# A change to a kernel

A Trainium2 kernel in Tile. Each change is traced through the code before it is run; then its result is given, and at the end why.

## The kernel

This version passes the check below. Parts that the changes do not touch are left out, as marked.

~~~python
from contextlib import ExitStack
import concourse.bass as bass
import concourse.tile as tile
from concourse import mybir
from concourse._compat import with_exitstack
from concourse.masks import make_identity
F32 = mybir.dt.float32
AF = mybir.ActivationFunctionType
ALU = mybir.AluOpType
AX = mybir.AxisListType
PSUM = bass.MemoryType.PSUM
P = 128
# ... lines 13 to 18 stand in the diff
    ctx: ExitStack,
    tc: tile.TileContext,
    x: bass.AP,
    W_in: bass.AP,
    conv_w: bass.AP,
    conv_b: bass.AP,
    dt_bias: bass.AP,
    A_log: bass.AP,
    D: bass.AP,
    gate_w: bass.AP,
    W_out: bass.AP,
    block_w: bass.AP,
    final_w: bass.AP,
    ffn_w: bass.AP,
    router_w: bass.AP,
    sw1: bass.AP,
    sb1: bass.AP,
    sw2: bass.AP,
    sb2: bass.AP,
    ew1: bass.AP,
    eb1: bass.AP,
    ew2: bass.AP,
    eb2: bass.AP,
    c: bass.AP,
    wmod: bass.AP,
    out: bass.AP,
):
    nc = tc.nc
    B, L, DM = x.shape
    NL, _, NPROJ = W_in.shape
    DI = W_out.shape[1]
    NH = D.shape[1]
    E, _, FH = ew1.shape
    NC = L // Q
    NB = DI // P
    NX = NB + 2
    KT = conv_w.shape[2]
    HB = P // HD
# ... lines 57 to 62 stand in the diff
    norm = ctx.enter_context(tc.tile_pool(name="norm", bufs=2))
    cT = const.tile([P, B], F32, name="cT")
    wm = const.tile([P, 6 * DM], F32, name="wm")
    bw = const.tile([P, NL], F32, name="bw")
    gw = const.tile([P, NL, NB], F32, name="gw")
    cw = const.tile([P, NL, NX, KT], F32, name="cw")
    cbias = const.tile([P, NL, NX], F32, name="cbias")
    dtb = const.tile([P, NL, NH], F32, name="dtb")
    negA = const.tile([P, NL, NH], F32, name="negA")
    Dch = const.tile([P, NL, NB], F32, name="Dch")
    fw = const.tile([P, DM], F32, name="fw")
    nw = const.tile([P, 1], F32, name="nw")
    hs = {}
    with nc.allow_non_contiguous_dma(reason="small parameters, laid out once"):
        nc.scalar.dma_start(cT, c.rearrange("b d -> d b"))
        nc.scalar.dma_start(wm, wmod)
        nc.gpsimd.dma_start(bw, block_w.rearrange("l p -> p l"))
        nc.gpsimd.dma_start(cw, conv_w.rearrange("l (k p) t -> p l k t", p=P))
        nc.gpsimd.dma_start(cbias, conv_b.rearrange("l (k p) -> p l k", p=P))
    ident = const.tile([P, P], F32, name="ident")
    make_identity(nc, ident)
    ones = const.tile([P, P], F32, name="ones")
    nc.gpsimd.memset(ones, 1.0)
    upto = const.tile([P, P], F32, name="upto")
# ... lines 87 to 92 stand in the diff
    nc.scalar.activation(sc, cT, AF.Silu)
    scb = const.tile([P, B, P], F32, name="scb")
    nc.vector.tensor_copy(scb, sc.unsqueeze(2).to_broadcast([P, B, P]))
    with nc.allow_non_contiguous_dma(reason="small parameters, laid out once"):
        nc.gpsimd.dma_start(
            dtb.rearrange("p l h -> p (l h)"),
# ... lines 99 to 110 left out
        nc.gpsimd.dma_start(fw, final_w.partition_broadcast(P))
        nc.gpsimd.dma_start(nw, ffn_w.unsqueeze(1))
    def step(gen):
        return gen is not None and next(gen, gen) is not gen
    def finish(gen):
        while step(gen):
            pass
# ... lines 118 to 123 stand in the diff
        rs = small.tile([P, NC], F32, tag="rs", name=f"rs{name}")
        for s in range(NC):
            nc.vector.bn_stats(st[:, s, :], xt[:, s, :])
        for s in range(NC):
            nc.vector.bn_aggr(mv[:, s, :], st[:, s, :])
        yield
        rsqrt(rs, mv[:, :, 1], 1.0, 1e-5)
        yield
        for s in range(NC):
            nc.vector.tensor_scalar(
                ht[:, s, :], xt[:, s, :], mv[:, s, 0:1], rs[:, s : s + 1], ALU.subtract, ALU.mult
            )
        nc.vector.tensor_mul(ht, ht, scale.unsqueeze(1).to_broadcast([P, NC, DM]))
        nc.vector.tensor_add(ht, ht, shift.unsqueeze(1).to_broadcast([P, NC, DM]))
        yield
# ... lines 139 to 147 stand in the diff
        yield
        hn = norm.tile([P, NC, DM], F32, tag="hn", name=f"hn{name}")
        for s in range(NC):
            nc.scalar.activation(hn[:, s, :], ht[:, s, :], AF.Copy, scale=rs[:, s : s + 1])
        for _ in range(rest):
            yield
        pt = bank(f"pt{name}")
        for s in range(NC):
            nc.tensor.transpose(pt[:, s * P : (s + 1) * P], hn[:, s, :], ident)
        hT = pool.tile([P, L], F32, tag="hT", name=f"hT{name}")
# ... lines 158 to 181 stand in the diff
        Wi, Wo, dg = {}, {}, {}
        hT, sz, xbc, px, pz = {}, {}, {}, {}, {}
        vs, us, rr, ww, dts, aa, pcs, cums, edec, dtd, crow, ecum = ({} for _ in range(12))
        dV, Ms, xTs, xds, xes, pg, py, st, gs, sqs, po = ({} for _ in range(11))
        def load_weights(l):
            Wi[l] = wp.tile([P, NPROJ], F32, tag="Wi", name=f"Wi{l}")
            nc.sync.dma_start(Wi[l], W_in[l])
            Wo[l] = wp.tile([P, NB, DM], F32, tag="Wo", name=f"Wo{l}")
            nc.sync.dma_start(Wo[l], W_out[l].rearrange("(k p) m -> p k m", p=P))
        def scale_weights(l):
            dg[l] = wp.tile([P, NB, P], F32, tag="dg", name=f"dg{l}")
            for k in range(NB):
# ... lines 194 to 205 stand in the diff
            hs[b] = ht
            yield from layernorm_mod(xt, md[:, 1, :], md[:, 0, :], ht, f"A{b}")
            yield from rms_transposed(b, 1e-5, bw[:, 0:1], f"A{b}", pbank, htp)
            hT[b] = hTs.pop(b)
        def renorm(u):
            l, b = divmod(u, B)
            yield from rms_transposed(b, 1e-5, bw[:, l + 1 : l + 2], f"_{u}", pbank, htp, NC - 2)
            hT[u + B] = hTs.pop(b)
        def project_x(v, k):
            l = v // B
            px[v, k] = pbank(f"px{v}_{k}")
            c0 = DI + k * P
            nc.tensor.matmul(px[v, k][:, :L], Wi[l][:, c0 : c0 + P], hT[v], start=True, stop=True)
        def project_z(v):
            l = v // B
            for k in range(NB):
                pz[v, k] = pbank(f"pz{v}_{k}")
                nc.tensor.matmul(pz[v, k][:, :L], Wi[l][:, k * P : (k + 1) * P], hT[v], start=True, stop=True)
        def conv_first(v, k):
# ... lines 225 to 227 left out
            nc.scalar.activation(
# ... lines 229 to 231 left out
                bias=cbias[:, l, k : k + 1],
                scale=cw[:, l, k, KT - 1 : KT],
# ... lines 234 to 244 left out
        def silu(v):
            sz[v] = szp.tile([P, NB, L], F32, tag="sz", name=f"sz{v}")
            for k in range(NB):
                nc.scalar.activation(sz[v][:, k, :], pz.pop((v, k))[:, :L], AF.Silu)
            nc.scalar.activation(xbc[v], xbc[v], AF.Silu)
        def project_dt(v):
            l = v // B
            g, bi = divmod(v, GROUP)
            pp = pbank(f"pdt{v}")
            for s in range(NC):
                nc.tensor.matmul(
                    pp[:, s * NH : (s + 1) * NH], hT[v][:, s * P : (s + 1) * P], Wi[l][:, DT0:], start=True, stop=True
                )
            if bi == 0:
                vs[g] = grp.tile([P, GROUP, n], F32, tag="v", name=f"v{g}")
            nc.vector.tensor_add(
                vs[g][:, bi, :].rearrange("p (s h) -> p s h", h=NH),
                pp[:, :n].rearrange("p (s h) -> p s h", h=NH),
# ... lines 263 to 269 stand in the diff
            m = GROUP * n
# ... lines 271 to 278 stand in the diff
            nc.vector.tensor_mul(r, q[:, 1, :], rec)
            nc.vector.tensor_mul(q[:, 2, :], q[:, 1, :], rec)
            nc.vector.scalar_tensor_tensor(w, q[:, 2, :], 0.25, r, ALU.mult, ALU.mult)
        def softplus_c(g):
            m = GROUP * n
            w = ww[g]
            u = pbank(f"spc{g}")[:, :m]
            nc.vector.tensor_scalar(u, w, 1.0 / 15, 1.0 / 13, ALU.mult, ALU.add)
            nc.vector.tensor_mul(u, u, w)
            for k in range(5, 2, -1):
                to = us[g] if k == 3 else u
                nc.vector.scalar_tensor_tensor(to, u, 1.0 / (2 * k + 1), w, ALU.add, ALU.mult)
        def softplus_d(g):
            l = g * GROUP // B
            m = GROUP * n
            r, w, v = rr.pop(g), ww.pop(g), vs.pop(g).rearrange("p g n -> p (g n)")
            u = pbank(f"spd{g}")[:, :m]
# ... lines 296 to 315 left out
        def sums_b(g):
            m = GROUP * n
            pc = pcs.pop(g)
            cums[g] = grp.tile([P, m], F32, tag="cum", name=f"cum{g}")
# ... lines 320 to 335 left out
        def decay_rows(i):
            u, s, g, h0 = where(i)
            dV[i] = df.tile([P, NH, Q], F32, tag="dV", name=f"dV{i}")
# ... lines 339 to 353 left out
        def decay_mask(i):
            nc.gpsimd.affine_select(
                out=dV[i],
                in_=dV[i],
                pattern=[[0, NH], [1, Q]],
                compare_op=ALU.is_ge,
                fill=-200.0,
                base=0,
                channel_multiplier=-1,
# ... lines 363 to 368 left out
        def transposes(i):
# ... lines 370 to 372 left out
            pt = psX.tile([P, 512], F32, tag="x", name=f"ptx{i}")
            for k in range(w // P):
                nc.tensor.transpose(pt[:, k * P : (k + 1) * P], xbc[u][:, k, t], ident)
            xTs[i] = w3.tile([P, DI + P], F32, tag="xT", name=f"xT{i}")
            nc.scalar.copy(xTs[i][:, :w], pt[:, :w])
        def weigh(i):
            u, s, g, h0 = where(i)
            xv = xTs[i][:, :DI].rearrange("p (h d) -> p h d", d=HD)
            xds[i] = w3.tile([P, NH, HD], F32, tag="xd", name=f"xd{i}")
            nc.gpsimd.tensor_mul(xds[i], xv, dts[g][:, h0 : h0 + NH].unsqueeze(2).to_broadcast([P, NH, HD]))
            if s < NC - 1:
                xes[i] = wk.tile([P, NH, HD], F32, tag="xe", name=f"xe{i}")
                nc.gpsimd.tensor_mul(
                    xes[i], xv, dtd[g][:, h0 : h0 + NH].unsqueeze(2).to_broadcast([P, NH, HD])
                )
        def gram(i):
            u, s, g, h0 = where(i)
            t = item_slice(i)
# ... lines 391 to 398 stand in the diff
            py[i] = psY.tile([P, 2 * NB, Q], F32, tag="y", name=f"py{i}")
            if s:
                for k in range(NB):
                    nc.tensor.matmul(
                        py[i][:, k, :],
                        st[i - 1][:, k * P : (k + 1) * P],
                        xbc[u][:, NB + 1, t],
# ... lines 406 to 409 left out
            if s < NC - 1:
                nc.tensor.matmul(
                    py[i][:, NB:, :],
                    xTs[i][:, DI:],
                    xes.pop(i).rearrange("p h d -> p (h d)"),
                    start=(s == 0),
                    stop=True,
                    skip_group_check=True,
                )
            xTs.pop(i)
        def state_decay(i):
# ... lines 421 to 427 stand in the diff
                    st[i - 1].rearrange("p (h d) -> p h d", d=HD),
                    edec[g][:, 1, h0 : h0 + NH].unsqueeze(2).to_broadcast([P, NH, HD]),
                )
        def state_next(i):
            u, s, g, h0 = where(i)
            if s:
                nc.vector.tensor_mul(py[i][:, :NB, :], py[i][:, :NB, :], ecum[u][:, :, s - 1, :])
            if s == NC - 1:
                return
            new = py[i][:, NB:, :].rearrange("p k q -> p (k q)")
            if s == 0:
                nc.scalar.copy(st[i], new)
            else:
                nc.vector.tensor_add(st[i], st[i], new)
        def chunk_out(i):
            u, s, g, h0 = where(i)
            l = u // B
            t = item_slice(i)
            xd, M = xds.pop(i), Ms.pop(i)
            for k in range(NB):
# ... lines 448 to 455 left out
                for j in range(HB):
                    h = k * HB + j
                    nc.tensor.matmul(
                        py[i][j * HD : (j + 1) * HD, k, :],
                        xd[:, h, :],
                        M[:, h, :],
                        start=False,
                        stop=True,
                        skip_group_check=True,
# ... lines 465 to 471 stand in the diff
            nc.scalar.activation(sqs[i], gs[i], AF.Square)
        def project_out(i):
            l = i // NC // B
            g, sq = gs.pop(i), sqs.pop(i)
            pp = psO.tile([P, 512], F32, tag="o", name=f"po{i}")
            for k in range(NB):
                nc.tensor.matmul(pp[:, DM : DM + 1], sq[:, k, :], ones[:, 0:1], start=(k == 0), stop=(k == NB - 1))
            for k in range(NB):
                nc.tensor.matmul(pp[:, :DM], g[:, k, :], Wo[l][:, k, :], start=(k == 0), stop=(k == NB - 1))
            po[i] = pp
        def out_scale(i):
            rs = small.tile([P, 1], F32, tag="rg", name=f"rg{i}")
            nc.vector.tensor_scalar(rs, po[i][:, DM : DM + 1], 1.0 / DI, 1e-5, ALU.mult, ALU.add)
            nc.gpsimd.tensor_tensor(rs, rs, mhalf[:, 0:1], ALU.pow)
            po[i] = po[i], rs
        def out_add(i):
            pp, rs = po.pop(i)
            b, s = i // NC % B, i % NC
            nc.vector.scalar_tensor_tensor(hs[b][:, s, :], pp[:, :DM], rs, hs[b][:, s, :], ALU.mult, ALU.add)
        def item(i):
            return 0 <= i < NI
        def unit(v):
            return 0 <= v < U
        def group_stages(p, stages):
            for stage, late in stages:
                q, r = divmod(p - late, NC)
                if r == 0 and unit(q) and q % GROUP == GROUP - 1:
                    stage(q // GROUP)
        actx.enter_context(tc.manual_schedule())
# ... lines 501 to 506 stand in the diff
            if (p + 2 * NC) % (NC * B) == 0 and unit(p // NC + 2):
                load_weights((p // NC + 2) // B)
            if p % (NC * B) == NC and unit(v):
                scale_weights(v // B)
            if p == NC:
                nc.scalar.activation(negA, negA, AF.Exp)
                nc.scalar.mul(negA, negA, -1.0)
            if (p + EARLY) % NC == 0 and 0 <= (p + EARLY) // NC < B:
                gens[(p + EARLY) // NC] = enter((p + EARLY) // NC)
            if t % NC == 3 and unit(t // NC - 1) and t // NC - 1 + B < U:
                gens[t // NC - 1 + B] = renorm(t // NC - 1)
# ... lines 518 to 553 left out
            if unit(vc):
                conv_tap(vc, jc, 2)
                conv_tap(vc, jc, 3)
                px.pop((vc, jc))
            for key in list(gens):
                if not step(gens[key]):
                    del gens[key]
            if j == 1 and unit(v):
                project_dt(v)
            group_stages(p, ((softplus_a, 2), (softplus_b, 3), (softplus_c, 5), (softplus_d, 6), (sums_b, 7)))
            if unit(v):
                project_x(v, j)
                conv_first(v, j)
            if j == 0 and unit(v - 1):
# ... lines 568 to 726 stand in the diff
    "L0_attn_conv_w",
    "L0_attn_conv_b",
    "L0_attn_dt_bias",
    "L0_attn_A_log",
    "L0_attn_D",
# ... lines 732 to 748 left out
def kernel(**inputs):
# ... lines 750 to 756 left out
    for name in _INS:
        a = _np.ascontiguousarray(inputs[name])
        arrays[f"in_{name}_dram"] = a
        args.append(
            nc.dram_tensor(f"in_{name}_dram", a.shape, _mybir.dt.from_np(a.dtype), kind="ExternalInput").ap()
        )
    shape = inputs["L0_attn_x"].shape
    args.append(nc.dram_tensor("out_0_dram", shape, _mybir.dt.float32, kind="ExternalOutput").ap())
# ... lines 765 to 768 left out
~~~

## The check

Each version is built for the chip and then run in the instruction-level simulator with its race detector on. The run must end, and the outputs must be finite and agree with the reference within bounds. A version can fail by a data race, a semaphore race, a deadlock, NaN or inf, wrong values, a read of memory that it has not written, or a refusal by the build. The simulator fills memory that was never written with NaN and refuses most reads of bytes that still belong to an earlier tile. Tile gives a tile its slot at its first write; tiles of one tag take their slots in the order in which the code first writes them, while other ready work may be reordered; a deadlock over slots is found when the kernel is built. The race detector takes semaphore waits and drains, with what follows from them, as order. Queue order serves between TensorE's matmuls and transposes, except in the row-tile case below; on another engine it does not order a compute instruction's write after an earlier compute instruction's read, whatever the distance. It also counts as data races, when nothing orders them, two engines on one PSUM bank and 32-partition quadrant, reads included; two matmuls from different row tiles of one tiling mode into one bank and quadrant; and two Pool instructions in which different Q7 cores both read or both write the same 16 partitions, the cores being counted from each operand's start partition. A wait on an engine's compute instruction covers its earlier compute instructions. Most reads of SBUF or PSUM bytes last written under another tensor's name are refused, padding included.

## Change 1, to the kernel above

~~~diff
--- before.py
+++ after.py
@@ -13,6 +13,7 @@
 Q = 128
 HD = 32
 GROUP = 2
+TT = 256
 LEAD = 4
 @with_exitstack
 def adaln_mamba_moe(
@@ -57,6 +58,10 @@
     FK = FH // P
     DT0 = NPROJ - NH
     E1 = E + 1
+    T = B * L
+    ER = T
+    NT = (2 * T + E * (TT - 1)) // TT
+    RW = DM + 2
     const = ctx.enter_context(tc.tile_pool(name="const", bufs=1))
     stay = ctx.enter_context(tc.tile_pool(name="stay", bufs=B))
     small = ctx.enter_context(tc.tile_pool(name="small", bufs=4))
@@ -87,6 +92,7 @@
     nc.gpsimd.affine_select(
         out=upto, in_=ones, pattern=[[1, P]], compare_op=ALU.is_ge, fill=0.0, base=0, channel_multiplier=-1
     )
+    unread = const.tile([P, DM], F32, name="unread")
     mhalf = const.tile([P, NC], F32, name="mhalf")
     nc.gpsimd.memset(mhalf, -0.5)
     sc = const.tile([P, B], F32, name="sc")
@@ -118,6 +124,9 @@
     def rsqrt(dst, src, scale, eps):
         nc.gpsimd.tensor_scalar(dst, src, scale, eps, ALU.mult, ALU.add)
         nc.gpsimd.tensor_tensor(dst, dst, mhalf[:, : dst.shape[1]], ALU.pow)
+    def squares(ht, ss):
+        for s in range(NC):
+            nc.scalar.activation(unread, ht[:, s, :], AF.Square, accum_out=ss[:, s : s + 1])
     def layernorm_mod(xt, scale, shift, ht, name):
         st = small.tile([P, NC, 6], F32, tag="st", name=f"st{name}")
         mv = small.tile([P, NC, 2], F32, tag="mv", name=f"mv{name}")
@@ -139,9 +148,7 @@
     def rms_transposed(b, eps, wcol, name, bank, pool, rest=1):
         ht = hs[b]
         ss = small.tile([P, NC], F32, tag="ss", name=f"ss{name}")
-        sq = norm.tile([P, NC, DM], F32, tag="hn", name=f"sqh{name}")
-        for s in range(NC):
-            nc.scalar.activation(sq[:, s, :], ht[:, s, :], AF.Square, accum_out=ss[:, s : s + 1])
+        squares(ht, ss)
         yield
         rs = small.tile([P, NC], F32, tag="rs", name=f"rr{name}")
         rsqrt(rs, ss, 1.0 / DM, eps)
@@ -158,24 +165,194 @@
         nc.scalar.activation(hT, pt[:, :L], AF.Copy, scale=wcol)
         hTs[b] = hT
     hTs = {}
+    fp = ctx.enter_context(tc.tile_pool(name="fp", bufs=1))
+    fx = ctx.enter_context(tc.tile_pool(name="fx", bufs=B))
+    frow = ctx.enter_context(tc.tile_pool(name="frow", bufs=3))
+    f1 = ctx.enter_context(tc.tile_pool(name="f1", bufs=1))
+    f2 = ctx.enter_context(tc.tile_pool(name="f2", bufs=2))
+    lists = ctx.enter_context(tc.tile_pool(name="lists", bufs=1, space=bass.MemoryType.DRAM))
+    rwT = fp.tile([P, E], F32, name="rwT")
+    b1 = fp.tile([P, E1, FK], F32, name="b1")
+    between = fp.tile([1, 1], F32, name="between")
+    b2 = fp.tile([E1, DM], F32, name="b2")
+    w1s = fp.tile([P, FH], F32, name="w1s")
+    w2s = fp.tile([P, FK, DM], F32, name="w2s")
+    rank = fp.tile([P, E], F32, name="rank")
+    below = fp.tile([P, P], F32, name="below")
+    base = fp.tile([P, NC, E], F32, name="base")
+    tok = fp.tile([P, NC], F32, name="tok")
+    blank = fp.tile([P, 2, RW], F32, name="blank")
+    taken = [fp.tile([P, E], F32, name="cum0")]
+    xg = lists.tile([E * ER + TT, RW], F32, name="xg")
+    yg = lists.tile([2 * T + TT, DM], F32, name="yg")
+    def prepare_experts():
+        with nc.allow_non_contiguous_dma(reason="small parameters, laid out once"):
+            nc.sync.dma_start(rwT, router_w.rearrange("e d -> d e"))
+            nc.sync.dma_start(b1[:, :E, :], eb1.rearrange("e (k p) -> p e k", p=P))
+            nc.sync.dma_start(b1[:, E, :], sb1.rearrange("(k p) -> p k", p=P))
+        nc.sync.dma_start(b2[:E, :], eb2)
+        nc.sync.dma_start(b2[E:, :], sb2.unsqueeze(0))
+        nc.sync.dma_start(w1s, sw1)
+        nc.sync.dma_start(w2s, sw2.rearrange("(k p) o -> p k o", p=P))
+        for e in range(E):
+            nc.gpsimd.memset(rank[:, e : e + 1], float(E - e))
+            nc.gpsimd.memset(base[:, :, e], float(e * ER))
+        nc.gpsimd.memset(taken[0], 0.0)
+        nc.gpsimd.memset(blank, 0.0)
+        exact = dict(allow_small_or_imprecise_dtypes=True)
+        yield
+        nc.gpsimd.tensor_sub(below, upto, ident)
+        nc.gpsimd.iota(tok, pattern=[[1, NC]], base=0, channel_multiplier=NC, **exact)
+        nc.gpsimd.iota(blank[:, :, DM + 1], pattern=[[1, 2]], base=2 * T, channel_multiplier=2, **exact)
+        for e in range(E + 1):
+            yield
+            n = ER if e < E else TT
+            nc.sync.dma_start(
+                xg[e * ER : e * ER + n, :].rearrange("(n p s) w -> p n (s w)", p=P, s=2),
+                blank.rearrange("p s w -> p (s w)").unsqueeze(1).to_broadcast([P, n // TT, 2 * RW]),
+            )
+        yield
+    gbs, xs, shared_in, scatters, late = {}, {}, {}, [], {}
+    def rejoin(b):
+        pm = pbank(f"pmF{b}")
+        nc.tensor.matmul(pm[:, : 4 * DM], scb[:, b, :], wm[:, 2 * DM :], start=True, stop=True)
+        pv = pm[:, : 4 * DM].rearrange("p (k d) -> p k d", d=DM)
+        gates = pv[:, 0:4:3, :]
+        yield
+        h = hs[b]
+        md = norm.tile([P, 2, DM], F32, tag="md", name=f"mdF{b}")
+        mag = f1.tile([P, 2, DM], F32, tag="mag", name=f"mag{b}")
+        sgn = f1.tile([P, 2, DM], F32, tag="sgn", name=f"sgn{b}")
+        nc.scalar.activation(mag, gates, AF.Abs)
+        nc.scalar.copy(md[:, 0, :], pv[:, 1, :])
+        nc.scalar.activation(md[:, 1, :], pv[:, 2, :], AF.Copy, bias=1.0)
+        ss = small.tile([P, NC], F32, tag="ss", name=f"ssF{b}")
+        squares(h, ss)
+        yield
+        nc.vector.tensor_scalar(sgn, gates, 0.0, 2.0, ALU.is_ge, ALU.mult)
+        nc.vector.tensor_scalar_max(mag, mag, 0.25)
+        gb = fx.tile([P, DM], F32, tag="gb", name=f"gb{b}")
+        gbs[b] = gb
+        ga = f1.tile([P, DM], F32, tag="ga", name=f"ga{b}")
+        nc.vector.scalar_tensor_tensor(ga, sgn[:, 0, :], -1.0, mag[:, 0, :], ALU.add, ALU.mult)
+        nc.vector.scalar_tensor_tensor(gb, sgn[:, 1, :], -1.0, mag[:, 1, :], ALU.add, ALU.mult)
+        nc.vector.tensor_mul(ga, ga, fw)
+        rs = small.tile([P, NC], F32, tag="rs", name=f"rrF{b}")
+        rsqrt(rs, ss, 1.0 / DM, 1e-5)
+        yield
+        for s in range(NC):
+            nc.vector.scalar_tensor_tensor(h[:, s, :], h[:, s, :], rs[:, s : s + 1], ga, ALU.mult, ALU.mult)
+        nc.vector.tensor_add(xs[b], xs[b], h)
+        yield from layernorm_mod(xs[b], md[:, 1, :], md[:, 0, :], h, f"F{b}")
+        ss = small.tile([P, NC], F32, tag="ss", name=f"ssG{b}")
+        squares(h, ss)
+        yield
+        rs = small.tile([P, NC], F32, tag="rs", name=f"rrG{b}")
+        rsqrt(rs, ss, 1.0 / DM, 1e-8)
+        yield
+        while len(scatters) > 2 * NC * 2:
+            scatter(*scatters.pop(0))
+        rows = [frow.tile([P, NC, RW], F32, tag=f"row{c}", name=f"row{c}_{b}") for c in range(2)]
+        for s in range(NC):
+            nc.scalar.activation(rows[0][:, s, :DM], h[:, s, :], AF.Copy, scale=rs[:, s : s + 1])
+        yield
+        pt = pbank(f"ptF{b}")
+        for s in range(NC):
+            nc.tensor.transpose(pt[:, s * P : (s + 1) * P], rows[0][:, s, :DM], ident)
+        nc.vector.tensor_copy(rows[1][:, :, :DM], rows[0][:, :, :DM])
+        yield
+        hT = h.rearrange("p s d -> p (s d)")
+        nc.scalar.activation(hT, pt[:, :L], AF.Copy, scale=nw)
+        yield
+        pr = pbank(f"pr{b}")
+        for s in range(NC):
+            nc.tensor.matmul(pr[:, s * E : (s + 1) * E], hT[:, s * P : (s + 1) * P], rwT, start=True, stop=True)
+        yield
+        def t3(tag):
+            return f2.tile([P, NC, E], F32, tag=tag, name=f"{tag}{b}")
+        def t2(tag):
+            return f2.tile([P, NC], F32, tag=tag, name=f"{tag}{b}")
+        def wide(col):
+            return col.unsqueeze(2).to_broadcast([P, NC, E])
+        p = t3("prob")
+        nc.scalar.activation(p.rearrange("p s e -> p (s e)"), pr[:, : NC * E], AF.Exp, scale=-1.0)
+        yield
+        rk = rank.unsqueeze(1).to_broadcast([P, NC, E])
+        nc.vector.tensor_scalar_add(p, p, 1.0)
+        nc.vector.reciprocal(p, p)
+        def first_largest(src, n):
+            m, r, oh = t2(f"m{n}"), t2(f"r{n}"), t3(f"oh{n}")
+            nc.vector.tensor_reduce(m, src, AX.X, ALU.max)
+            nc.vector.tensor_tensor(oh, src, wide(m), ALU.is_equal)
+            nc.vector.tensor_mul(oh, oh, rk)
+            nc.vector.tensor_reduce(r, oh, AX.X, ALU.max)
+            nc.vector.tensor_tensor(oh, oh, wide(r), ALU.is_equal)
+            return m, oh
+        m1, oh1 = first_largest(p, 1)
+        rest = t3("rest")
+        nc.vector.scalar_tensor_tensor(rest, oh1, -2.0, p, ALU.mult, ALU.add)
+        m2, oh2 = first_largest(rest, 2)
+        mx, before = t3("mx"), t3("before")
+        nc.vector.tensor_add(mx, oh1, oh2)
+        nc.vector.tensor_copy(before[:, 0, :], taken[b])
+        for s in range(1, NC):
+            nc.vector.tensor_add(before[:, s, :], before[:, s - 1, :], mx[:, s - 1, :])
+        taken.append(fp.tile([P, E], F32, name=f"cum{b + 1}"))
+        nc.vector.tensor_add(taken[b + 1], before[:, NC - 1, :], mx[:, NC - 1, :])
+        yield
+        den = t2("den")
+        nc.vector.scalar_tensor_tensor(den, m1, 1e-6, m2, ALU.add, ALU.add)
+        nc.vector.reciprocal(den, den)
+        cm = fx.tile([P, NC, E1], F32, tag="cm", name=f"cm{b}")
+        nc.vector.memset(cm[:, :, E:], 1.0)
+        nc.vector.tensor_mul(p, mx, p)
+        nc.vector.tensor_mul(cm[:, :, :E], p, wide(den))
+        for c, m in enumerate((m1, m2)):
+            nc.vector.tensor_mul(rows[c][:, :, DM], m, den)
+            nc.vector.tensor_scalar_add(rows[c][:, :, DM + 1], tok, float(c * T + b * L))
+        pp = pbank(f"pos{b}")
+        n = NC * E
+        nc.tensor.matmul(pp[:, :n], below, mx.rearrange("p s e -> p (s e)"), start=True, stop=False)
+        nc.tensor.matmul(pp[:, :n], ones, before.rearrange("p s e -> p (s e)"), start=False, stop=True)
+        yield
+        pos = t3("pos")
+        nc.vector.tensor_add(pos, pp[:, :n].rearrange("p (s e) -> p s e", e=E), base)
+        for c, oh in enumerate((oh1, oh2)):
+            at = t2(f"at{c}")
+            nc.vector.tensor_mul(oh, oh, pos)
+            nc.vector.tensor_reduce(at, oh, AX.X, ALU.add)
+            ix = frow.tile([P, NC], mybir.dt.uint32, tag=f"ix{c}", name=f"ix{c}_{b}")
+            nc.vector.tensor_copy(ix, at)
+            for s in range(NC):
+                scatters.append((xg, rows[c][:, s, :], ix[:, s : s + 1], "rows"))
+        shared_in[b] = hT, cm
+        yield
+    def scatter(to, of, ix, group):
+        nc.gpsimd.memset(between, 0.0)
+        i = nc.gpsimd.indirect_dma_start(
+            out=to, out_offset=bass.IndirectOffsetOnAxis(ap=ix, axis=0), in_=of, in_offset=None
+        )
+        tc.declare_no_dep(i.ins, group=group, reason="the rows that they write are distinct")
+        tc.add_to_no_dep_group(group, i.ins)
+    front = ctx.enter_context(ExitStack())
+    psP = front.enter_context(tc.tile_pool(name="psP", bufs=3, space=PSUM))
+    def pbank(name):
+        return psP.tile([P, 512], F32, tag="p", name=name)
     with ExitStack() as actx:
         wp = actx.enter_context(tc.tile_pool(name="wp", bufs=2))
-        xin = actx.enter_context(tc.tile_pool(name="xin", bufs=4))
         htp = actx.enter_context(tc.tile_pool(name="htp", bufs=4))
-        szp = actx.enter_context(tc.tile_pool(name="szp", bufs=5))
-        xbp = actx.enter_context(tc.tile_pool(name="xbp", bufs=6))
+        szp = actx.enter_context(tc.tile_pool(name="szp", bufs=4))
+        xbp = actx.enter_context(tc.tile_pool(name="xbp", bufs=5))
         grp = actx.enter_context(tc.tile_pool(name="grp", bufs=3))
+        one = actx.enter_context(tc.tile_pool(name="one", bufs=1))
         wk = actx.enter_context(tc.tile_pool(name="wk", bufs=2))
         w3 = actx.enter_context(tc.tile_pool(name="w3", bufs=3))
         df = actx.enter_context(tc.tile_pool(name="df", bufs=6))
         rows = actx.enter_context(tc.tile_pool(name="rows", bufs=3, space=bass.MemoryType.DRAM))
-        psP = actx.enter_context(tc.tile_pool(name="psP", bufs=3, space=PSUM))
         psX = actx.enter_context(tc.tile_pool(name="psX", bufs=1, space=PSUM))
         psG = actx.enter_context(tc.tile_pool(name="psG", bufs=1, space=PSUM))
         psY = actx.enter_context(tc.tile_pool(name="psY", bufs=2, space=PSUM))
         psO = actx.enter_context(tc.tile_pool(name="psO", bufs=1, space=PSUM))
-        def pbank(name):
-            return psP.tile([P, 512], F32, tag="p", name=name)
         U = NL * B
         NI = U * NC
         n = NC * NH
@@ -194,12 +371,12 @@
                 nc.gpsimd.tensor_scalar_mul(Wo[l][:, k, :], Wo[l][:, k, :], gw[:, l, k : k + 1])
                 nc.gpsimd.tensor_scalar_mul(dg[l][:, k, :], ident, Dch[:, l, k : k + 1])
         def enter(b):
-            xt = xin.tile([P, NC, DM], F32, tag="x", name=f"x{b}")
+            xs[b] = xt = fx.tile([P, NC, DM], F32, tag="x", name=f"x{b}")
             nc.sync.dma_start(xt, x[b].rearrange("(s p) d -> p s d", p=P))
             yield
             pm = pbank(f"pmA{b}")
             nc.tensor.matmul(pm[:, : 2 * DM], scb[:, b, :], wm[:, : 2 * DM], start=True, stop=True)
-            md = xin.tile([P, 2, DM], F32, tag="md", name=f"mdA{b}")
+            md = norm.tile([P, 2, DM], F32, tag="md", name=f"mdA{b}")
             nc.scalar.copy(md[:, 0, :], pm[:, :DM])
             nc.scalar.activation(md[:, 1, :], pm[:, DM : 2 * DM], AF.Copy, bias=1.0)
             ht = stay.tile([P, NC, DM], F32, tag="h", name=f"h{b}")
@@ -263,7 +440,7 @@
                 dtb[:, l, :].unsqueeze(1).to_broadcast([P, NC, NH]),
             )
         def softplus_a(g):
-            us[g] = u = grp.tile([P, GROUP * n], F32, tag="u", name=f"u{g}")
+            us[g] = u = one.tile([P, GROUP * n], F32, tag="u", name=f"u{g}")
             nc.scalar.activation(u, vs[g].rearrange("p g n -> p (g n)"), AF.Abs)
             nc.scalar.activation(u, u, AF.Exp, scale=-1.0)
         def softplus_b(g):
@@ -271,8 +448,8 @@
             u = us[g]
             q = pbank(f"spb{g}").rearrange("p (k m) -> p k m", m=m)
             rec = wk.tile([P, m], F32, tag="rec", name=f"rec{g}")
-            rr[g] = r = grp.tile([P, m], F32, tag="r", name=f"r{g}")
-            ww[g] = w = grp.tile([P, m], F32, tag="w", name=f"w{g}")
+            rr[g] = r = one.tile([P, m], F32, tag="r", name=f"r{g}")
+            ww[g] = w = one.tile([P, m], F32, tag="w", name=f"w{g}")
             nc.vector.tensor_scalar_add(q[:, 0, :], u, 2.0)
             nc.vector.reciprocal(rec, q[:, 0, :])
             nc.vector.tensor_scalar_mul(q[:, 1, :], u, 2.0)
@@ -391,8 +568,8 @@
             pg[i] = psG.tile([P, Q], F32, tag="g", name=f"pg{i}")
             nc.tensor.matmul(pg[i], xbc[u][:, NB, t], xbc[u][:, NB + 1, t], start=True, stop=True)
         def mix(i):
-            Ms[i] = wk.tile([P, NH, Q], F32, tag="M", name=f"M{i}")
-            nc.vector.tensor_mul(Ms[i], dV.pop(i), pg.pop(i).unsqueeze(1).to_broadcast([P, NH, Q]))
+            Ms[i] = dV.pop(i)
+            nc.vector.tensor_mul(Ms[i], Ms[i], pg.pop(i).unsqueeze(1).to_broadcast([P, NH, Q]))
         def state_out(i):
             u, s, g, h0 = where(i)
             t = item_slice(i)
@@ -421,7 +598,7 @@
             u, s, g, h0 = where(i)
             if s == NC - 1:
                 return
-            st[i] = w3.tile([P, DI], F32, tag="st", name=f"st{i}")
+            st[i] = wk.tile([P, DI], F32, tag="st", name=f"st{i}")
             if s:
                 nc.gpsimd.tensor_mul(
                     st[i].rearrange("p (h d) -> p h d", d=HD),
@@ -465,7 +642,7 @@
                     )
         def gate(i):
             u, s, g, h0 = where(i)
-            gs[i] = w3.tile([P, NB, Q], F32, tag="g", name=f"g{i}")
+            gs[i] = wk.tile([P, NB, Q], F32, tag="g", name=f"g{i}")
             nc.vector.tensor_mul(gs[i], py.pop(i)[:, :NB, :], sz[u][:, :, item_slice(i)])
         def square(i):
             sqs[i] = wk.tile([P, NB, Q], F32, tag="sq", name=f"sq{i}")
@@ -501,6 +678,13 @@
         gens = {}
         EARLY = 8
         for t in range(-NC * LEAD - EARLY, NI + 4):
+            if t == NC:
+                gens["experts"] = prepare_experts()
+            b, s = divmod(t - NC * (U - B) - NC - 2, NC)
+            if s == 0 and 0 <= b < B:
+                gens[U + b] = rejoin(b)
+            if scatters:
+                scatter(*scatters.pop(0))
             p = t + NC * LEAD
             v, j = divmod(p, NC)
             vc, jc = divmod(p - 1, NC)
@@ -568,159 +752,181 @@
                 project_z(v - 1)
             if item(t + 4):
                 decay_rows(t + 4)
-    fp = ctx.enter_context(tc.tile_pool(name="fp", bufs=1))
-    f2 = ctx.enter_context(tc.tile_pool(name="f2", bufs=2))
-    fx = ctx.enter_context(tc.tile_pool(name="fx", bufs=3))
-    psA = ctx.enter_context(tc.tile_pool(name="psA", bufs=4, space=PSUM))
-    psD = ctx.enter_context(tc.tile_pool(name="psD", bufs=2, space=PSUM))
+    fc = ctx.enter_context(tc.tile_pool(name="fc", bufs=1))
+    fh = ctx.enter_context(tc.tile_pool(name="fh", bufs=2))
+    fw3 = ctx.enter_context(tc.tile_pool(name="fw3", bufs=4))
+    psS = front.enter_context(tc.tile_pool(name="psS", bufs=2, space=PSUM))
+    def shared(b):
+        hT, cm = shared_in.pop(b)
+        pc = pbank(f"pcm{b}")
+        for s in range(NC):
+            nc.tensor.matmul(pc[:E1, s * P : (s + 1) * P], cm[:, s, :], ident, start=True, stop=True)
+        cmT = fh.tile([E1, L], F32, tag="cmT", name=f"cmT{b}")
+        nc.scalar.copy(cmT, pc[:E1, :L])
+        hd = fh.tile([P, FK, L], F32, tag="hds", name=f"hds{b}")
+        for k in range(FK):
+            ph = pbank(f"phs{b}_{k}")
+            nc.tensor.matmul(ph[:, :L], w1s[:, k * P : (k + 1) * P], hT, start=True, stop=True)
+            if k % 2:
+                nc.vector.tensor_scalar(hd[:, k, :], ph[:, :L], b1[:, E, k : k + 1], 0.0, ALU.add, ALU.max)
+            else:
+                nc.scalar.activation(hd[:, k, :], ph[:, :L], AF.Relu, bias=b1[:, E, k : k + 1])
+            yield
+        pe = psS.tile([P, NC, DM], F32, tag="d", name=f"pes{b}")
+        for s in range(NC):
+            t = slice(s * P, (s + 1) * P)
+            nc.tensor.matmul(pe[:, s, :], cmT[:, t], b2, start=True, stop=False)
+            for k in range(FK):
+                nc.tensor.matmul(pe[:, s, :], hd[:, k, t], w2s[:, k, :], start=False, stop=(k == FK - 1))
+            yield
+        acc = fh.tile([P, NC, DM], F32, tag="acc", name=f"acc{b}")
+        nc.vector.tensor_mul(acc, pe, gbs[b].unsqueeze(1).to_broadcast([P, NC, DM]))
+        nc.gpsimd.tensor_add(xs[b], xs[b], acc)
+    exact = dict(allow_small_or_imprecise_dtypes=True)
+    ahead = fc.tile([P, E, ER // TT], F32, name="ahead")
+    nc.gpsimd.iota(ahead, pattern=[[0, E], [TT, ER // TT]], base=0, channel_multiplier=0, **exact)
+    tiles = fc.tile([P, NT, E], F32, name="tiles")
+    nc.gpsimd.iota(tiles, pattern=[[1, NT], [0, E]], base=0, channel_multiplier=0, **exact)
+    tab = {}
+    def tables():
+        pn = pbank("pn")
+        nc.tensor.matmul(pn[:, :E], ones, taken[B], start=True, stop=True)
+        yield
+        full = fc.tile([P, E, ER // TT], F32, name="full")
+        nc.vector.tensor_tensor(
+            full, pn[:, :E].unsqueeze(2).to_broadcast([P, E, ER // TT]), ahead, ALU.is_gt
+        )
+        c = fc.tile([P, E], F32, name="c")
+        nc.vector.tensor_reduce(c, full, AX.X, ALU.add)
+        ends = fc.tile([P, E], F32, name="ends")
+        nc.vector.tensor_copy(ends, c)
+        for e in range(1, E):
+            nc.vector.tensor_add(ends[:, e : e + 1], ends[:, e - 1 : e], c[:, e : e + 1])
+        starts = fc.tile([P, E], F32, name="starts")
+        nc.vector.tensor_sub(starts, ends, c)
+        def wide(v):
+            return v.unsqueeze(1).to_broadcast([P, NT, E])
+        mine, past = (fc.tile([P, NT, E], F32, name=n) for n in ("mine", "past"))
+        nc.vector.tensor_tensor(past, tiles, wide(ends), ALU.is_ge)
+        nc.vector.tensor_tensor(mine, tiles, wide(starts), ALU.is_ge)
+        nc.vector.tensor_sub(mine, mine, past)
+        at, ex, row = (fc.tile([P, NT], F32, name=n) for n in ("at", "ex", "row"))
+        nc.vector.tensor_reduce(ex, past, AX.X, ALU.add)
+        nc.vector.tensor_tensor(past, tiles, wide(starts), ALU.subtract)
+        nc.vector.tensor_mul(past, past, mine)
+        nc.vector.tensor_reduce(at, past, AX.X, ALU.add)
+        nc.vector.tensor_scalar_mul(row, ex, float(ER))
+        nc.vector.scalar_tensor_tensor(row, at, float(TT), row, ALU.mult, ALU.add)
+        nc.vector.tensor_scalar_min(ex, ex, float(E - 1))
+        tab["to"] = to = fc.tile([P, 2, NT], mybir.dt.int32, name="to")
+        nc.vector.tensor_copy(to[:1, 0, :], ex[:1])
+        nc.vector.tensor_copy(to[:1, 1, :], row[:1])
+        yield
+        tab["b1"] = bs = fc.tile([P, NT, FK], F32, name="bs")
+        for k in range(FK):
+            nc.vector.tensor_mul(past, mine, wide(b1[:, :E, k]))
+            nc.vector.tensor_reduce(bs[:, :, k], past, AX.X, ALU.add)
+            yield
     def bank(name):
         return psA.tile([P, 512], F32, tag="a", name=name)
-    rwT = fp.tile([P, E], F32, name="rwT")
-    w1 = fp.tile([P, E1, FH], F32, name="w1")
-    b1 = fp.tile([P, E1, FK], F32, name="b1")
-    w2 = fp.tile([P, E1, FK, DM], F32, name="w2")
-    b2 = fp.tile([E1, DM], F32, name="b2")
-    with nc.allow_non_contiguous_dma(reason="small parameters, laid out once"):
-        nc.sync.dma_start(rwT, router_w.rearrange("e d -> d e"))
-        nc.sync.dma_start(b1[:, :E, :], eb1.rearrange("e (k p) -> p e k", p=P))
-        nc.sync.dma_start(b1[:, E, :], sb1.rearrange("(k p) -> p k", p=P))
-    nc.sync.dma_start(b2[:E, :], eb2)
-    nc.sync.dma_start(b2[E:, :], sb2.unsqueeze(0))
-    nc.sync.dma_start(w1[:, E, :], sw1)
-    nc.sync.dma_start(w2[:, E, :, :], sw2.rearrange("(k p) o -> p k o", p=P))
-    for e in range(E):
-        nc.sync.dma_start(w1[:, e, :], ew1[e])
-        nc.sync.dma_start(w2[:, e, :, :], ew2[e].rearrange("(k p) o -> p k o", p=P))
-    rank = fp.tile([P, E], F32, name="rank")
-    for e in range(E):
-        nc.gpsimd.memset(rank[:, e : e + 1], float(E - e))
-    gbs, xs = {}, {}
-    def rejoin(b):
-        xs[b] = fx.tile([P, NC, DM], F32, tag="x", name=f"xF{b}")
-        nc.sync.dma_start(xs[b], x[b].rearrange("(s p) d -> p s d", p=P))
-        pm = bank(f"pmF{b}")
-        nc.tensor.matmul(pm[:, : 4 * DM], scb[:, b, :], wm[:, 2 * DM :], start=True, stop=True)
-        pv = pm[:, : 4 * DM].rearrange("p (k d) -> p k d", d=DM)
-        gates = pv[:, 0:4:3, :]
-        sgn = f2.tile([P, 2, DM], F32, tag="sgn", name=f"sgn{b}")
-        nc.vector.tensor_scalar(sgn, gates, 0.0, 2.0, ALU.is_ge, ALU.mult)
-        mag = f2.tile([P, 2, DM], F32, tag="mag", name=f"mag{b}")
-        nc.scalar.activation(mag, gates, AF.Abs)
-        nc.vector.tensor_scalar_max(mag, mag, 0.25)
-        gb = f2.tile([P, DM], F32, tag="gb", name=f"gb{b}")
-        gbs[b] = gb
-        ga = f2.tile([P, DM], F32, tag="ga", name=f"ga{b}")
-        nc.vector.scalar_tensor_tensor(ga, sgn[:, 0, :], -1.0, mag[:, 0, :], ALU.add, ALU.mult)
-        nc.vector.scalar_tensor_tensor(gb, sgn[:, 1, :], -1.0, mag[:, 1, :], ALU.add, ALU.mult)
-        nc.vector.tensor_mul(ga, ga, fw)
-        md = norm.tile([P, 2, DM], F32, tag="md", name=f"mdF{b}")
-        nc.scalar.copy(md[:, 0, :], pv[:, 1, :])
-        nc.vector.tensor_scalar_add(md[:, 1, :], pv[:, 2, :], 1.0)
-        sq = norm.tile([P, NC, DM], F32, tag="hn", name=f"sqF{b}")
-        nc.scalar.activation(sq, hs[b], AF.Square)
-        ss = small.tile([P, NC], F32, tag="ss", name=f"ssF{b}")
-        nc.vector.tensor_reduce(ss, sq, AX.X, ALU.add)
-        rs = small.tile([P, NC], F32, tag="rs", name=f"rrF{b}")
-        rsqrt(rs, ss, 1.0 / DM, 1e-5)
-        yield
-        for s in range(NC):
-            nc.vector.scalar_tensor_tensor(
-                hs[b][:, s, :], hs[b][:, s, :], rs[:, s : s + 1], ga, ALU.mult, ALU.mult
-            )
-        nc.vector.tensor_add(xs[b], xs[b], hs[b])
-        yield from layernorm_mod(xs[b], md[:, 1, :], md[:, 0, :], hs[b], f"F{b}")
-        yield from rms_transposed(b, 1e-8, nw, f"F{b}", bank, fx)
-        yield
-        yield from route(b)
-    def route(b):
-        pr = bank(f"pr{b}")
-        for s in range(NC):
-            nc.tensor.matmul(
-                pr[:, s * E : (s + 1) * E], hTs[b][:, s * P : (s + 1) * P], rwT, start=True, stop=True
-            )
-        def t3(tag):
-            return f2.tile([P, NC, E], F32, tag=tag, name=f"{tag}{b}")
-        def t2(tag):
-            return f2.tile([P, NC], F32, tag=tag, name=f"{tag}{b}")
-        def wide(col):
-            return col.unsqueeze(2).to_broadcast([P, NC, E])
-        rk = rank.unsqueeze(1).to_broadcast([P, NC, E])
-        p = t3("prob")
-        nc.scalar.activation(p.rearrange("p s e -> p (s e)"), pr[:, : NC * E], AF.Exp, scale=-1.0)
-        yield
-        nc.vector.tensor_scalar_add(p, p, 1.0)
-        nc.vector.reciprocal(p, p)
-        def first_largest(src, n):
-            m, r, oh = t2(f"m{n}"), t2(f"r{n}"), t3(f"oh{n}")
-            nc.vector.tensor_reduce(m, src, AX.X, ALU.max)
-            nc.vector.tensor_tensor(oh, src, wide(m), ALU.is_equal)
-            nc.vector.tensor_mul(oh, oh, rk)
-            nc.vector.tensor_reduce(r, oh, AX.X, ALU.max)
-            nc.vector.tensor_tensor(oh, oh, wide(r), ALU.is_equal)
-            return m, oh
-        m1, oh1 = first_largest(p, 1)
-        rest = t3("rest")
-        nc.vector.scalar_tensor_tensor(rest, oh1, -2.0, p, ALU.mult, ALU.add)
-        m2, oh2 = first_largest(rest, 2)
-        den = t2("den")
-        nc.vector.scalar_tensor_tensor(den, m1, 1e-6, m2, ALU.add, ALU.add)
-        nc.vector.reciprocal(den, den)
-        cm = f2.tile([P, NC, E1], F32, tag="cm", name=f"cm{b}")
-        nc.gpsimd.memset(cm[:, :, E:], 1.0)
-        nc.vector.tensor_add(oh1, oh1, oh2)
-        nc.vector.tensor_mul(oh1, oh1, p)
-        nc.vector.tensor_mul(cm[:, :, :E], oh1, wide(den))
-        yield
-        pc = bank(f"pcm{b}")
-        for s in range(NC):
-            nc.tensor.matmul(pc[:E1, s * P : (s + 1) * P], cm[:, s, :], ident, start=True, stop=True)
-        cmT = f2.tile([E1, L], F32, tag="cmT", name=f"cmT{b}")
-        nc.scalar.copy(cmT, pc[:E1, :L])
-        routes[b] = cm, cmT
-    routes = {}
-    finish(rejoin(0))
-    for b in range(B):
-        cm, cmT = routes.pop(b)
-        acc = f2.tile([P, NC, DM], F32, tag="acc", name=f"acc{b}")
-        def hidden(e):
-            hd = f2.tile([P, FK, L], F32, tag="hd", name=f"hd{b}_{e}")
+    xts, w1x, w2x, rows_in, hds = {}, {}, {}, {}, {}
+    def fetch(j):
+        to = tab["to"]
+        e = nc.sync.value_load(to[:1, 0, j : j + 1], min_val=0, max_val=E - 1)
+        r = nc.sync.value_load(to[:1, 1, j : j + 1], min_val=0, max_val=E * ER)
+        w1x[j] = fw3.tile([P, FH], F32, tag="w1", name=f"w1_{j}")
+        nc.sync.dma_start(w1x[j], ew1[bass.ds(e, 1)].rearrange("o d h -> d (o h)"))
+        rows_in[j] = fw3.tile([P, 2, RW], F32, tag="rows", name=f"rows{j}")
+        nc.sync.dma_start(rows_in[j], xg[bass.ds(r, TT), :].rearrange("(p s) w -> p s w", s=2))
+        w2x[j] = fw3.tile([P, FK, DM], F32, tag="w2", name=f"w2_{j}")
+        nc.sync.dma_start(w2x[j], ew2[bass.ds(e, 1)].rearrange("o (k p) d -> p (o k) d", p=P))
+    def turn(j):
+        pt = psT.tile([P, 2, P], F32, tag="t", name=f"pt{j}")
+        for s in range(2):
+            nc.tensor.transpose(pt[:, s, :], rows_in[j][:, s, :DM], ident)
+        xts[j] = fh.tile([P, TT], F32, tag="xt", name=f"xt{j}")
+        nc.scalar.activation(xts[j], pt.rearrange("p s t -> p (s t)"), AF.Copy, scale=nw)
+    def hidden(j):
+        hds[j] = hd = fh.tile([P, FK, TT], F32, tag="hd", name=f"hd{j}")
+        xt, w1 = xts.pop(j), w1x.pop(j)
+        for half in range(2):
+            ph = bank(f"ph{j}_{half}").rearrange("p (k t) -> p k t", t=TT)
+            ks = range(half * FK // 2, (half + 1) * FK // 2)
+            for i, k in enumerate(ks):
+                nc.tensor.matmul(ph[:, i, :], w1[:, k * P : (k + 1) * P], xt, start=True, stop=True)
+            for i, k in enumerate(ks):
+                bias = tab["b1"][:, j, k : k + 1]
+                if half:
+                    nc.vector.tensor_scalar(hd[:, k, :], ph[:, i, :], bias, 0.0, ALU.add, ALU.max)
+                else:
+                    nc.scalar.activation(hd[:, k, :], ph[:, i, :], AF.Relu, bias=bias)
+    def combine(j):
+        hd, w2, rows = hds.pop(j), w2x.pop(j), rows_in.pop(j)
+        pe = psD.tile([P, 2, DM], F32, tag="d", name=f"pe{j}")
+        for s in range(2):
             for k in range(FK):
-                ph = bank(f"ph{b}_{e}_{k}")
-                nc.tensor.matmul(ph[:, :L], w1[:, e, k * P : (k + 1) * P], hTs[b], start=True, stop=True)
-                if k % 2:
-                    nc.vector.tensor_scalar(hd[:, k, :], ph[:, :L], b1[:, e, k : k + 1], 0.0, ALU.add, ALU.max)
-                else:
-                    nc.scalar.activation(hd[:, k, :], ph[:, :L], AF.Relu, bias=b1[:, e, k : k + 1])
-            return hd
-        def combine(e, hd):
-            pe = psD.tile([P, NC, DM], F32, tag="d", name=f"pe{b}_{e}")
-            for s in range(NC):
-                t = slice(s * P, (s + 1) * P)
-                if e == E:
-                    nc.tensor.matmul(pe[:, s, :], cmT[:, t], b2, start=True, stop=False)
-                for k in range(FK):
-                    nc.tensor.matmul(
-                        pe[:, s, :], hd[:, k, t], w2[:, e, k, :], start=(k == 0 and e < E), stop=(k == FK - 1)
-                    )
-            if e == E:
-                nc.scalar.copy(acc, pe)
-            else:
-                for s in range(NC):
-                    nc.vector.scalar_tensor_tensor(
-                        acc[:, s, :], pe[:, s, :], cm[:, s, e : e + 1], acc[:, s, :], ALU.mult, ALU.add
-                    )
-        coming = rejoin(b + 1) if b + 1 < B else None
-        order = [E, *range(E)]
-        hd = hidden(order[0])
-        for i, e in enumerate(order):
-            nxt = hidden(order[i + 1]) if i + 1 < len(order) else None
-            combine(e, hd)
-            hd = nxt
-            step(coming)
-        finish(coming)
-        nc.vector.tensor_mul(acc, acc, gbs[b].unsqueeze(1).to_broadcast([P, NC, DM]))
-        nc.vector.tensor_add(acc, acc, xs[b])
-        nc.sync.dma_start(out[b].rearrange("(s p) d -> p s d", p=P), acc)
+                nc.tensor.matmul(
+                    pe[:, s, :], hd[:, k, s * P : (s + 1) * P], w2[:, k, :], start=(k == 0), stop=(k == FK - 1)
+                )
+        ix = fh.tile([P, 2], mybir.dt.uint32, tag="ix", name=f"ix_{j}")
+        nc.vector.tensor_copy(ix, rows[:, :, DM + 1])
+        y = fh.tile([P, 2, DM], F32, tag="y", name=f"y{j}")
+        for s in range(2):
+            nc.vector.tensor_scalar_mul(y[:, s, :], pe[:, s, :], rows[:, s, DM : DM + 1])
+        for s in range(2):
+            scatter(yg, y[:, s, :], ix[:, s : s + 1], "results")
+    with tc.manual_schedule():
+        first = None
+        tail = [iter(rejoin_left) for rejoin_left in gens.values()]
+        making = None
+        b = 0
+        while True:
+            for g in list(tail):
+                if not step(g):
+                    tail.remove(g)
+            for _ in range(2):
+                if scatters:
+                    scatter(*scatters.pop(0))
+            if making is None and b < B and b in shared_in:
+                making = shared(b)
+                b += 1
+            if making is not None and not step(making):
+                making = None
+            if not tail and not tab:
+                tab["steps"] = tables()
+            if "steps" in tab and not step(tab["steps"]):
+                tab["steps"] = None
+            if not tail and making is None and b == B and not scatters and tab.get("steps", 0) is None:
+                break
+        front.close()
+        psT = ctx.enter_context(tc.tile_pool(name="psT", bufs=2, space=PSUM))
+        psA = ctx.enter_context(tc.tile_pool(name="psA", bufs=4, space=PSUM))
+        psD = ctx.enter_context(tc.tile_pool(name="psD", bufs=2, space=PSUM))
+        for j in range(3):
+            fetch(j)
+        turn(0)
+        turn(1)
+        hidden(0)
+        for j in range(NT):
+            if j + 3 < NT:
+                fetch(j + 3)
+            if j + 1 < NT:
+                hidden(j + 1)
+            if j + 2 < NT:
+                turn(j + 2)
+            combine(j)
+        for b in range(B):
+            ys = []
+            for c in range(2):
+                y = fw3.tile([P, NC, DM], F32, tag=f"y{c}", name=f"y{c}_{b}")
+                r = c * T + b * L
+                eng = nc.sync if c else nc.scalar
+                eng.dma_start(y, yg[r : r + L, :].rearrange("(p s) d -> p s d", s=NC))
+                ys.append(y)
+            nc.vector.tensor_add(ys[0], ys[0], ys[1])
+            nc.vector.tensor_mul(ys[0], ys[0], gbs[b].unsqueeze(1).to_broadcast([P, NC, DM]))
+            nc.vector.tensor_add(xs[b], xs[b], ys[0])
+            nc.sync.dma_start(out[b].rearrange("(s p) d -> p s d", p=P), xs[b])
 _INS = [
     "L0_attn_x",
     "L0_attn_W_in",
~~~

### Trace

**Step 1. The diff in order.**
- Constants: `TT = 256`, `T = B * L`, `ER = T`, `NT`, `RW = DM + 2`.
- `unread` becomes the write-only target of `squares`, in place of a `hn` tile.
- Pools added or moved ahead of the main loop: `fp`, `fx` (bufs=B), `frow` (bufs=3), `f1`, `f2`, and DRAM `lists` with `xg` and `yg`.
- `prepare_experts` loads small weights, writes `base`, `tok` and `blank`, and fills `xg`.
- `rejoin` now runs inside the main loop, fills `row0`/`row1`/`ix0`/`ix1` and queues scatters. `scatter` issues one indirect DMA from Pool.
- `psP` moves to `front`. `xin` goes. szp, xbp, `u`, `r`, `w`, `st` and `g` lose slots, and `M` reuses `dV`.
- The main loop starts `experts` and the rejoins, and issues one scatter per trip.
- The tail runs `shared`, `tables`, `fetch`, `turn`, `hidden`, `combine` and the final gather.

**Step 2. Who writes `xg` and `yg` before they are read?** The fill loop covers `e*ER` to `e*ER+ER` for each expert, and `TT` rows at `E*ER`. That is all `E * ER + TT` rows. `blank` holds zeros and, in column DM+1, 2T + 2p + s, which runs from 2T to 2T+255 and stays inside `yg`. Column DM+1 of a real row is `c*T + b*L + NC*p + s`. The final read uses `(p s)` with s=NC, the same numbering. All 2T rows of `yg` get a writer. Coverage closes.

**Step 3. Are the positions distinct?** `below` is `upto - ident`, so it is 1 only for m > k. `below` on `mx` counts earlier partitions, and `ones` on `before` counts earlier chunks and batches. Adding `base` gives a separate range of T rows to each expert. `rest` lowers the first choice by 2, so the second differs. The "rows" group really does write distinct rows.

**Step 4. Tile tables.** A whole unused tile has mine = 0, at = 0, ex = E and row = E*ER, which is the blank chunk. Its expert is clipped to E-1. Its weight is 0, so its y is 0. Values close. Several such tiles name the same rows 2T to 2T+255 while the "results" group says that rows are distinct. y has two slots, so j+2 follows j, but j and j+1 may be unordered. The Trainium skill's DMA page (DMA: Bandwidth & Descriptors) says that DMAs on one queue have no write order. This is a possible race, late in the kernel; how the declared group is treated is not shown.

**Step 5. PSUM.** Main loop: psP 3 + psX 1 + psG 1 + psY 2 + psO 1 = 8 banks. Tail: psP 3 + psS 2. After `front.close()`: psT 2 + psA 4 + psD 2 = 8. `[P, 2, P]` is 1 KiB, and ph holds 2 × 256 columns, one bank when FK = 4. Space closes.

**Step 6. Is `h` ready for rejoin?** With NC = 4 (`renorm` passes `NC - 2`, and `pt` of 512 columns holds L), rejoin(b) starts at t = 4(U-B+b) + 6. Its `squares` is one trip later. Renorm of a unit u squares at 4(u+1)+3, and for u = U-B+b that is the same trip. This closes.

**Step 7. Rejoin by steps.** Each loop trip advances every generator once.
- 0: pm.
- 1: mag, md, squares.
- 2: ga, gb, rsqrt.
- 3: h, xs, bn_aggr.
- 4: rsqrt.
- 5: modulate.
- 6: squares.
- 7: rsqrt.
- 8: the `while`, then first write of row0.
- 9: transposes, and first write of row1 by `tensor_copy`.
- 10: hT.
- 11: pr.
- 12: Exp.
- 13: choices.
- 14: den and pp.
- 15: pos, and eight `scatters.append` calls.

mag, sgn and ga live for one or two steps against a period of 4. md lives from step 1 to step 5, and the older generator is stepped first, so its last read is written before the new first write. Those tags close.

**Step 8. Do three slots suffice for row0 and row1?** Rejoin b's rows need the slots of b-3. Those are free only when the scatters that read them have been issued and have finished. When rejoin b is at step 8, b-1 is at step 12 (not queued), b-2 at step 16 (queued one trip ago) and b-3 at step 20 (queued five trips ago). The guard is

`while len(scatters) > 2 * NC * 2: scatter(*scatters.pop(0))`

This allows 16 entries to remain, two whole sets. The queue at that moment can be exactly the sets of b-2 and b-3. The guard counts b-1's rows as though they were queued, but they are not yet in the list.

**Step 9. By hand.** The loop issues one scatter per trip, `if scatters: scatter(*scatters.pop(0))`, and each rejoin adds 8 per 4 trips. Let T3 be the trip of step 8 for b=3.
- Set 0 was queued at T3-5 and set 1 at T3-1. Issued at T3-4 to T3: 5. Left: 11, of which 3 belong to row1_0. The guard does nothing. row0_0 is done, since c=0 is appended first.
- Trip T3+1: a sixth is issued, then `tensor_copy` first writes row1_3. row1_0, row1_1 and row1_2 hold the three slots, and row1_0 has two unissued readers.
- Step 8 for b=4, at T3+4: 16 were left after set 2 was queued, and one is issued, leaving 15. Of those, 7 are set 1, so three readers of row0_1 are unissued. The guard passes 15. The ScalarE `activation` into row0_4 needs that slot.

For larger b the backlog reaches 16 and all of set b-3 is pending.

**Step 10. Can Pool run ahead and free it?** The remaining scatters are written in later trips. Between them Pool has `weigh`, which reads `xTs` from `nc.scalar.copy`, and `out_scale`'s pow on an `rs` from VectorE. The producer of `rs` stands behind the blocked `tensor_copy` on VectorE. Per the skill's PSUM page, these queues are strict FIFO. The code is under `tc.manual_schedule()`, so the written order is what is laid out. The cycle is: row write, slot release, later scatter, earlier Pool op, op behind the row write.

**Step 11. Does the size reach this?** The tail issues two scatters per round, so it matters whether b=3 and b=4 reach step 8 in the main loop. T3 = 4(U-B)+26, and the loop ends at 4U+3. With B = 4 or 5 the tail drains in time. From B = 6 row1_3 is short of two scatters inside the loop, and from B = 7 b=4 also falls there. B is not printed. The diff trims szp, xbp, w, r, M, st and g to make room beside pools of B slots, which points to a large B.

**Step 12. The bank tag at large B.** pp lives from step 14 to step 15 beside px and the two pz banks of `project_z`, four live for three slots if B exceeds 8. The lines that call `silu` are left out, so this stays a second suspicion of the same kind.

**Step 13. Weighing.** Values, coverage, banks and positions close. The dump-row race is possible but late. The row slots are met first, while the kernel is built: the guard lets b-3's readers stay unissued when b needs the slot. The forecast is a deadlock over slots, with the unseen B as the main doubt.

Verdict before the run: it deadlocks (chance of passing: 24 in 100).

### Result

The version deadlocked.

~~~text
DeadlockException: Deadlock detected!
Tile po122_9933 (needed by I-9934, InstMatmult from kernel.py::655) is waiting for a slot of tag 'o' of pool 'psO' (bufs=1); all of that tag's slots are held by po121_9830.
Tile row1_3_9790 (needed by I-9884, InstTensorCopy from kernel.py::262) is waiting for a slot of tag 'row1' of pool 'frow' (bufs=3); all of that tag's slots are held by row1_0_8763, row1_1_9079, row1_2_9442.
If the tiles on a line above must be live at the same time, raise bufs= for their tag or give some of them another tag.
  line 971, in kernel: with _tile.TileContext(nc) as tc:
~~~

## Trying a fix

Steps 8 to 10 found this. `row1_3` (I-9884) waits on `row1_0`, `row1_1` and `row1_2` in `frow`; `row1_0` has unissued scatters. `po122` waits on `po121`, likely because its reader stands behind that VectorE copy. The guard must leave only set b-2 queued, 2 * NC entries.

~~~diff
--- before.py
+++ after.py
@@ -251,5 +251,5 @@
         rsqrt(rs, ss, 1.0 / DM, 1e-8)
         yield
-        while len(scatters) > 2 * NC * 2:
+        while len(scatters) > 2 * NC:
             scatter(*scatters.pop(0))
         rows = [frow.tile([P, NC, RW], F32, tag=f"row{c}", name=f"row{c}_{b}") for c in range(2)]
~~~

At step 8, set b-1 is not queued, so at most 2 * NC entries left all belong to b-2. Every reader of `row0` and `row1` of b-3 is then written before the new rows, and three slots suffice. No space is added. The burst reads finished `ix` tiles. The main remaining risk is later: several dump-row writes in the "results" group, whose treatment is not shown, and the table and expert code that the deadlock hid. Chance of passing: 66 in 100.

The patched version failed with a data race.

~~~text
RaceCondition: Single-core race (core 0)
WRITE(yg_138) without proper synchronization with prior op WRITE(yg_138) that updates DMASW0_49 to 304, but this WRITE only waited on DMASW0_49 >= 288. Both are SDMA packets (numbered per (queue, engine) ring, over the whole run, in the order their producers registered them): prior is packet #144 on SWDGE queue 0 (qPoolDynamic) engine 12; current is packet #146 on SWDGE queue 0 (qPoolDynamic) engine 12: same ring (engine 12), but no packet from #144 up to (not including) #146 carries DMB or WB, and a bit on the later packet itself orders nothing before it. Remedy: DMB or WB on the earlier pack [cut]
[cut]
~~~

### A second try, on top of the first

The first fault is gone: the kernel was built and ran into the tail, where the dump-row race of step 4 now shows. The message, which is cut, sets two WRITEs to `yg`, #144 and #146, on engine 12; the later waited for DMASW0_49 >= 288, not 304. Every blank entry of `xg` names 2T + 2p + s, so unused tiles j and j+1 both write those rows of `yg`. `y` has two slots, which orders only j+2 after j, and the "results" group drops the order between neighbours on a claim of distinct rows. Packets two apart fit equal s of neighbouring tiles. A repair must make that claim true: each tile gets its own TT dump rows, offset by j * TT only where the entry is at least 2T. Dropping the group would also order the real rows. The "rows" group is distinct by step 3.

~~~diff
--- before.py
+++ after.py
@@ -185,5 +185,5 @@
     taken = [fp.tile([P, E], F32, name="cum0")]
     xg = lists.tile([E * ER + TT, RW], F32, name="xg")
-    yg = lists.tile([2 * T + TT, DM], F32, name="yg")
+    yg = lists.tile([2 * T + NT * TT, DM], F32, name="yg")
     def prepare_experts():
         with nc.allow_non_contiguous_dma(reason="small parameters, laid out once"):
@@ -870,5 +870,8 @@
                 )
         ix = fh.tile([P, 2], mybir.dt.uint32, tag="ix", name=f"ix_{j}")
-        nc.vector.tensor_copy(ix, rows[:, :, DM + 1])
+        own = fh.tile([P, 2], F32, tag="own", name=f"own{j}")
+        nc.vector.tensor_scalar(own, rows[:, :, DM + 1], float(2 * T), float(j * TT), ALU.is_ge, ALU.mult)
+        nc.vector.tensor_add(own, own, rows[:, :, DM + 1])
+        nc.vector.tensor_copy(ix, own)
         y = fh.tile([P, 2, DM], F32, tag="y", name=f"y{j}")
         for s in range(2):
~~~

Tile j now sends blank entries to 2T + j * TT up to TT - 1 rows further, inside the enlarged `yg`; real rows keep their numbers, so all "results" writes are distinct. The final reads still cover only 2T written rows. `own` holds two floats per partition in each of two slots, and `yg` grows only in DRAM. The remaining doubt is whether the final reads are ordered after every grouped write. Chance of passing: 80 in 100.

The patched version passed the check.

The pass confirms both cures for the check; neither version ran on a chip. The first rerun tested the guard alone, the second rerun both. The group still drops the order between its scatters, now truthfully. Given up: `yg` grows, and the guard issues scatters in bursts: in the main loop three at b=3, then four for each later batch. "Packets two apart fit equal s of neighbouring tiles" stays unconfirmed: the message names no tile, and partly filled tiles write dump rows too.

## Why change 1 failed

Before the change there were no queued scatters and no row tiles for them to read.

The race of the first rerun rests on a second rule: where no semaphore wait or drain orders two DMAs, a write is not ordered after an earlier write within one ring when, as in the message, no packet between carries DMB or WB, and nothing is ordered across rings. A group that drops dependencies is sound only if any two of its writes that nothing else orders go to distinct rows. Before the change nothing was scattered; each batch's sum stayed in `acc`.

On a chip. The build stops while the instructions are being ordered, so no program exists and nothing reaches a chip.

The trace in hindsight. The forecast was right. Step 9 decided it: its 11 entries and two unissued readers recount correctly. Step 6 leans on a renorm that never runs: for u = U-B+b the condition `t // NC - 1 + B < U` fails, since it admits only u below U-B. The offset in trips is still that of the renorms that do run. Step 11 rested on the unprinted B; the result settles that the size reaches the fault. Step 12 has a wrong bound: at step 14 of b=0, `project_z(v - 1)` needs B above 8, but `project_x(v, j)` has v = U-B+9 and needs B above 9, so four banks are live only then. It also leaned on left-out lines; both reruns were built, so no deadlock over that tag occurs at the checked size. Step 4 foresaw the race on `yg` that the first rerun met, but left out the blank rows that pad partly filled tiles, which name rows of the same range. The patched version gives both kinds their own rows for each tile.

To carry over. When queued work reads rotating tiles, check by hand that every reader of the tile leaving the rotation is issued before the new first write. A limit on queue length shows that only if it is set without counting newer batches that have not yet joined the queue. Where a group of writes is declared distinct, check its padding rows too.
